# A change to a kernel

A Trainium2 kernel in raw Bass. Each change is traced through the code before it is run; then its result is given, and at the end why.

## The inputs

The reference program's inputs, by name, type and shape:

~~~text
x: float32 [2, 1024, 256]
ctx_1024: float32 [2, 64, 256]
mask_BxSxS2_bk1: bool [2, 1024, 64]
L0_attn_w_q: float32 [16, 256, 64]
L0_attn_w_k: float32 [16, 256, 64]
L0_attn_w_v: float32 [16, 256, 64]
L0_attn_w_o: float32 [1024, 256]
L0_xattn_W_kv: float32 [256, 512]
L0_xattn_b_kv: float32 [512]
L0_xattn_W_q: float32 [256, 256]
L0_xattn_b_q: float32 [256]
L0_xattn_W1: float32 [256, 1024]
L0_xattn_b1: float32 [1024]
L0_xattn_W2: float32 [1024, 256]
L0_xattn_b2: float32 [256]
L0_ffn_Wr: float32 [256, 8]
L0_ffn_br: float32 [8]
L0_ffn_W1: float32 [8, 256, 1024]
L0_ffn_b1: float32 [8, 1024]
L0_ffn_W2: float32 [8, 1024, 256]
L0_ffn_b2: float32 [8, 256]
L1_attn_W_qkv: float32 [256, 768]
L1_attn_b_qkv: float32 [768]
L1_attn_W_proj: float32 [256, 256]
L1_attn_b_proj: float32 [256]
L1_xattn_wq: float32 [256, 256]
L1_xattn_wk: float32 [256, 256]
L1_xattn_wv: float32 [256, 256]
L1_xattn_wo: float32 [256, 256]
L1_ffn_clip_x: float32 [1]
L1_ffn_clip_down: float32 [1]
L1_ffn_w_gate: float32 [704, 256]
L1_ffn_w_up: float32 [704, 256]
L1_ffn_w_down: float32 [256, 704]
~~~

## The kernel

This version passes the check below. Parts that the changes do not touch are left out, as marked.

~~~python
from contextlib import ExitStack
import concourse.bass as bass
from concourse import mybir
F32 = mybir.dt.float32
FR = mybir.dt.float32r
BF = mybir.dt.bfloat16
U8 = mybir.dt.uint8
I32 = mybir.dt.int32
ALU = mybir.AluOpType
ACT = mybir.ActivationFunctionType
AX = mybir.AxisListType
B, S, D, T = 2, 1024, 256, 2048
NT = T // 128
EPS = 1e-5
MAGIC = 12582912.0
IR = [128] * 5 + [64]
C_BK, C_BQ, C_B1, C_MB1, C_LQ, C_LK = 0, 2, 4, 12, 76, 80
SEMAPHORES = ("normed io0 io1 io2 io3 t_xl a_max t_tr a_wp a_pj a_low a_cp a_mhd a_nz a_n a_rw a_exp a_z a_pv a_add a_dn "
              "a_y a_wo a_ve a_yd c_kT c_qe c_vd ident a_vw a_vp a_zero row0 row1 a_s t_xh a_qk a_wr rows c_kv a_vr cols "
              "c_l1 c_l0 c_l2 c_wqs c_q c_s c_sub c_exp c_E c_e0 c_et c_aT c_o c_oh c_ol m_fin m_w2 m_g0 m_a m_gl m_y "
# ... lines 21 to 27 stand in the diff
        self.sem, self.n = sem, 0
    def up(self):
        self.n += 1
        return self.n
def pump(steps, n):
    for _ in range(n):
        while steps:
            try:
                next(steps[0])
                break
            except StopIteration:
                steps.pop(0)
class Work:
    def __init__(self):
        self.parts, self.left = [], 0
    def add(self, steps, n):
        self.parts.append([steps, n])
        self.left += n
    def step(self):
        part = self.parts[0]
        next(part[0])
        part[1] -= 1
        self.left -= 1
        if not part[1]:
            self.parts.pop(0)
def program(nc, A, out):
    ctx = ExitStack()
    with ctx:
        s = {n: ctx.enter_context(nc.semaphore(n)) for n in SEMAPHORES}
        def sb(c, name, shape, dt=F32):
            return c.enter_context(nc.sbuf_tensor(name, shape, dt))
        PS = ctx.enter_context(nc.psum_tensor("PS", [128, 8, 512], F32))
        def mm(e, o, l, r, start, stop, shared=False):
            return e.matmul(o, l, r, start=start, stop=stop, skip_group_check=shared)
        def mm3(e, o, l, r, first, last, shared=False):
            (lh, ll), (rh, rl) = l, r
            mm(e, o, lh, rh, first, False, shared)
            mm(e, o, ll, rh, False, False, shared)
            return mm(e, o, lh, rl, False, last, shared)
        kp = "(k p) n -> p k n"
        ident = sb(ctx, "ident", [128, 128])
        X = sb(ctx, "X", [128, NT, D])
        cols = sb(ctx, "cols", [128, A["cols"].shape[1]])
        st_s = sb(ctx, "st_s", [128, NT, 6])
        st_a = sb(ctx, "st_a", [128, NT, 2])
        st_r = sb(ctx, "st_r", [128, 5, NT])
        c = ExitStack()
        a_V = sb(c, "a_V", [128, 8, 1024])
        QS = [[sb(c, f"a_QS{i}{j}", [128, S], FR) for j in range(2)] for i in range(2)]
        KH = [[sb(c, f"a_KH{i}{j}", [128, S], FR) for j in range(2)] for i in range(2)]
        QM = [[sb(c, f"a_QM{i}{j}", [128, S], FR) for j in range(2)] for i in range(2)]
        KL = [[sb(c, f"a_KL{i}{j}", [128, S], FR) for j in range(2)] for i in range(2)]
        a_sum = [sb(c, f"a_sum{i}", [128, S]) for i in range(4)]
        a_one = sb(c, "a_one", [128, 64])
        a_nm = sb(c, "a_nm", [128, 2, 16])
        a_mh = sb(c, "a_mh", [16, 2, 128], FR)
        sb(c, "a_gap", [128, 32])
        a_Z = sb(c, "a_Z", [128, 8, S])
        N_P = 5
        a_P = sb(c, "a_P", [128, N_P, S])
        a_wo = a_P[:, 3:5, :].rearrange("p a (c n) -> p (a c) n", n=D)
        a_wv = a_P[:, 0:2, :].rearrange("p a (c n) -> p (a c) n", n=512)
        a_wr = sb(c, "a_wr", [128, 512])
        a_wh, a_wl = sb(c, "a_wh", [128, 512], FR), sb(c, "a_wl", [128, 512], FR)
        with ExitStack() as c1:
            a_xh, a_xl = sb(c1, "a_xh", [128, 2, S], FR), sb(c1, "a_xl", [128, 2, S], FR)
        a_wo1 = sb(c, "a_wo1", [128, 8, D])
        c.close()
        rows = sb(ctx, "rows", [128, 5, D])
        ones = sb(ctx, "ones", [128, 128])
        xh, xl = sb(ctx, "xh", [128, 2, T], FR), sb(ctx, "xl", [128, 2, T], FR)
        s_wr = sb(ctx, "s_wr", [128, 512])
        s_wh, s_wl = sb(ctx, "s_wh", [128, 512], FR), sb(ctx, "s_wl", [128, 512], FR)
        s_vh, s_vl = sb(ctx, "s_vh", [128, 512], FR), sb(ctx, "s_vl", [128, 512], FR)
        s_wp = sb(ctx, "s_wp", [128, 2, D])
        V1 = sb(ctx, "s_V", [128, 8, 16, 32])
        cm = ExitStack()
        raw1, raw2 = sb(cm, "m_raw1", [128, 2, 1024]), sb(cm, "m_raw2", [128, 8, D])
        Ws = [dict(w1h=sb(cm, f"m_w1h{i}", [128, 2, 1024], FR), w1l=sb(cm, f"m_w1l{i}", [128, 2, 1024], FR),
                   w2h=sb(cm, f"m_w2h{i}", [128, 8, D], FR), w2l=sb(cm, f"m_w2l{i}", [128, 8, D], FR))
# ... lines 108 to 112 left out
        m_L, m_D, m_G = (sb(cm, f"m_{x}", [128, NT, 8]) for x in ("L", "D", "G"))
        m_sc = sb(cm, "m_sc", [128, 8, NT])
# ... lines 115 to 129 left out
        c_sm = sb(c, "c_sm", [128, 3, NT])
# ... lines 131 to 165 left out
        x_sm = sb(c, "x_sm", [128, 3, 16])
        x_rd = sb(c, "x_rd", [128, 2, 3, 16])
        NE = 6
        x_E = [sb(c, f"x_E{i}", [128, 1024]) for i in range(NE)]
# ... lines 170 to 176 left out
        f_cl = sb(c, "f_cl", [128, 2])
        f_s4 = sb(c, "f_s4", [128, 2])
        f_s1 = sb(c, "f_s1", [128, 12])
        f_xq = sb(c, "f_xq", [128, 2, T], BF)
        f_Xr = [sb(c, f"f_Xr{i}", [128, D]) for i in range(3)]
        f_H = sb(c, "f_H", [128, 6, T])
        f_sil = [sb(c, f"f_sil{i}", [128, 512]) for i in range(2)]
# ... lines 184 to 188 left out
        def norm_steps(e, own, tiles, waits):
# ... lines 190 to 192 left out
            for j in tiles:
                if j in waits:
                    e.wait_ge(*waits[j])
                e.bn_stats(st_s[:, j, :], X[:, j, :]).then_inc(own.sem, 1)
# ... lines 197 to 204 left out
            e.tensor_scalar(v1, var, EPS, None, ALU.add).then_inc(own.sem, 1)
# ... lines 206 to 212 left out
            e.tensor_scalar(r0.bitcast(I32), t1.bitcast(I32), -1.0, 1597463007.0, ALU.mult, ALU.add).then_inc(own.sem, 1)
# ... lines 214 to 219 left out
            for _ in range(3):
# ... lines 221 to 229 left out
                e.scalar_tensor_tensor(r0, t2, 1.5, r0, ALU.add, ALU.mult).then_inc(own.sem, 1)
                t = own.up()
                yield
            for j in tiles:
                e.wait_ge(own.sem, t)
                e.tensor_scalar(X[:, j, :], X[:, j, :], st_a[:, j, 0:1], st_r[:, 0, j:j + 1],
# ... lines 236 to 248 left out
        def pe_l0(e):
            def turned(b):
                for i in range(4):
# ... lines 252 to 258 left out
                    for j in range(2):
                        for k in range(2):
                            t = e.transpose(PS[:, 4 + i % 2, k * 256 + j * 128:k * 256 + (j + 1) * 128],
                                            X[:, j0 + j, k * 128:(k + 1) * 128], ident[:, :])
# ... lines 263 to 512 left out
        def dve_l0(e, own):
# ... lines 514 to 533 left out
            def maximum(n, m):
# ... lines 535 to 539 left out
                e.tensor_reduce(a_nm[:, n % 2, 8 * a + i:8 * a + i + 1], PS[:, bk:bk + 2, :], AX.XY, ALU.max,
                                negate=True).then_inc(s["a_max"], 1)
            def inverse(n, half, bk):
                for c in range(2):
                    r = PS[:, bk, c * 256:c * 256 + 256]
                    e.wait_ge(s["a_dn"], 2 * n + half + 1)
                    e.reciprocal(r, r).then_inc(own.sem, 1)
# ... lines 547 to 553 left out
            def out_tile(b, jj):
                e.wait_ge(s["a_y"], jj + 1)
                e.scalar_tensor_tensor(X[:, jj, :], X[:, jj, :], 2.0, PS[:, Y_B[b][jj % 4], 0:256],
                                       ALU.mult, ALU.add).then_inc(s["a_yd"], 1)
# ... lines 558 to 566 left out
            for b in range(B):
# ... lines 568 to 570 left out
                if b:
                    for j in range(8):
                        out_tile(0, j)
                        if j % 4 == 3:
                            pump([norm(j - 3)], 99)
                for x in range(N_G):
# ... lines 577 to 585 left out
                    if x >= 16 and t in (8, 9, 13, 14):
                        pump([quotient], 2 if t in (8, 13) else 1)
# ... lines 588 to 595 left out
                for half in range(2):
                    pump([inverse(n0 + 7, half, half)], 3)
            e.wait_ge(s["rows"], 16)
            e.wait_ge(s["c_kv"], 2)
            e.tensor_tensor(c_v[:, :], PS[:, 7, 0:256], rows[:, 0, :], ALU.add).then_inc(s["c_vd"], 1)
            for j in range(8, 12):
                out_tile(1, j)
            pump([norm(8)], 99)
            softmax = context_softmax(e, own, 0, 7)
            for j in range(12, 16):
                out_tile(1, j)
                if j in (13, 14):
                    pump([softmax], 2 if j == 13 else 3)
            slow = [norm(12)]
            for g in range(2):
                for m in range(2):
                    pump(slow, 7)
                    context_out_low(e, g, m, 2 + m)
        def pool_l0(e):
# ... lines 615 to 644 left out
            for b in range(B):
                value_weights(b)
                weights(8 * b + 1)
                for x in range(N_G):
                    g, n, k = N_G * b + x, 8 * b + x // 16, x % 8
                    if k:
# ... lines 651 to 656 left out
                        e.tensor_tensor(o[:, :], a_P[:, (g - 1) % N_P, :] if k == 1 else o[:, :], a_P[:, g % N_P, :],
                                        ALU.add).then_inc(s["a_add"], 1)
                    if x % 16 == 7 and n % 8 < 7 and n + 2 < 16:
                        weights(n + 2)
        def sp_l0(e):
            def tokens(g):
                e.dma_start(X[:, 4 * g:4 * g + 4, :], xv[:, 4 * g:4 * g + 4, :]).then_inc(s[f"io{g}"], 16)
# ... lines 664 to 724 left out
        for g in range(4):
            n = 50 + 30 * (g // 2) + 4 * (g % 2)
            at(n, "gates turned", g)
            at(n + 1, "gated bias", g, 0)
            at(n + 2, "gated bias", g, 1)
# ... lines 730 to 734 left out
        count, before = {"m_b7": 0, "m_gT": 0}, ("c_ol", 8)
        for n in sorted(plan):
            for what in plan[n]:
                if what[0] in ("turn", "logits", "gates turned", "gated bias"):
# ... lines 739 to 749 left out
        def context_tokens(e, i, bk):
            e.wait_ge(s["normed"], 2 * i + 2)
            for j in range(2):
                for k in range(2):
                    t = e.transpose(PS[:, bk, k * 256 + j * 128:k * 256 + (j + 1) * 128],
                                    X[:, 2 * i + j, k * 128:(k + 1) * 128], ident[:, :])
# ... lines 756 to 784 left out
        def context_query_out(e, g, m, bk):
            e.wait_ge(s["c_q"], 2 * g + m + 1)
            e.activation(c_qT[:, m, (g % 2) * 512:(g % 2) * 512 + 512], PS[:, bk, :], ACT.Identity,
                         bias=cols[:, C_BQ + m:C_BQ + m + 1]).then_inc(s["c_qe"], 1)
# ... lines 789 to 795 left out
        def context_softmax(e, own, b, bk):
# ... lines 797 to 800 left out
            e.tensor_reduce(mx, ps, AX.X, ALU.max).then_inc(own.sem, 1)
# ... lines 802 to 807 left out
            e.tensor_reduce(su, e8, AX.X, ALU.add).then_inc(own.sem, 1)
# ... lines 809 to 811 left out
            e.reciprocal(rc, su).then_inc(own.sem, 1)
# ... lines 813 to 840 left out
        def pe_rest(e):
# ... lines 842 to 877 left out
            for n in range(max(plan) + 1):
# ... lines 879 to 913 left out
                for what in plan.get(n, []):
# ... lines 915 to 918 left out
                    if what[0] == "turn":
# ... lines 920 to 922 left out
                        for i in range(2):
                            for k in range(2):
                                t = e.transpose(PS[:, 7, k * 256 + i * 128:k * 256 + (i + 1) * 128],
                                                X[:, j + i, k * 128:(k + 1) * 128], ident[:, :])
# ... lines 927 to 947 left out
        def act_rest(e):
            e.wait_ge(s["cols"], 16)
            e.wait_ge(s["c_kv"], 1)
            for m in range(2):
                ins = e.activation(c_kT[:, m, :], PS[:, 6, m * 128:(m + 1) * 128], ACT.Identity,
                                   bias=cols[:, C_BK + m:C_BK + m + 1])
# ... lines 954 to 971 left out
            for n in range(max(plan) + 1):
                if n < N_SEQ:
# ... lines 974 to 979 left out
                    e.activation(m_gh[r][:, :], PS[:, 4 + n % 3, :], func, bias=cols[:, bcol:bcol + 1]).then_inc(s["m_gh"], 1)
                    if n >= R_M:
                        e.wait_ge(s["m_gl"], n - R_M + 1)
                    e.activation(m_g0[r][:, :], PS[:, 4 + n % 3, :], func, bias=cols[:, bcol:bcol + 1]).then_inc(s["m_g0"], 1)
# ... lines 984 to 998 left out
        def gate_steps(e, own, h):
# ... lines 1000 to 1012 left out
            e.tensor_reduce(v(MX), l, AX.X, ALU.max).then_inc(own.sem, 1)
# ... lines 1014 to 1027 left out
            for i in range(-1, 26):
                if 0 <= i < 25:
# ... lines 1030 to 1034 left out
                    e.tensor_tensor(v(TM), v(LO), v(DM), ALU.add).then_inc(own.sem, 1)
# ... lines 1036 to 1046 left out
                e.tensor_reduce(v(SU), dd, AX.X, ALU.add).then_inc(own.sem, 1)
# ... lines 1048 to 1054 left out
                elif i < 25:
# ... lines 1056 to 1064 left out
                    e.tensor_tensor(v(LO), v(LO), v(DH), ALU.add).then_inc(own.sem, 1)
# ... lines 1066 to 1068 left out
            e.reciprocal(v(GG), v(SU)).then_inc(own.sem, 1)
# ... lines 1070 to 1078 left out
        def dve_rest(e, own):
            e.memset(ones[:, :], 1.0)
            softmax = context_softmax(e, own, 1, 3)
            def early(what):
                if what[0] == "tokens":
                    context_tokens_low(e, what[1], what[2])
                elif what[0] == "scores":
                    pump([softmax], 2)
                elif what[0] == "out":
                    context_out_low(e, what[1], what[2], what[3])
            slow, gates, gated, held, xat = Work(), Work(), set(), [], {}
            def finish(jb):
                ex, g = jobs[jb]
                e.wait_ge(s["m_y"], 8 * jb + 8)
                for q in range(4):
                    j = 4 * g + q
                    ps = PS[:, 2 * (jb % 2) + q // 2, (q % 2) * 256:(q % 2) * 256 + 256]
                    if ex < 0:
                        e.wait_ge(s["c_xb"], j + 1)
                        e.tensor_tensor(X[:, j, :], ps, X[:, j, :], ALU.add).then_inc(s["m_fin"], 1)
                    else:
# ... lines 1100 to 1102 left out
                        e.scalar_tensor_tensor(X[:, j, :], ps, m_G[:, j, ex:ex + 1], X[:, j, :],
                                               ALU.mult, ALU.add).then_inc(s["m_fin"], 1)
                    xat[j] = (s["m_fin"], 4 * jb + q + 1)
            for n in range(max(plan) + 1):
# ... lines 1107 to 1122 left out
                if n == 7:
                    pump([softmax], 3)
                for what in plan.get(n, []):
                    if what[0] == "norm":
                        tiles = range(4 * what[2], 4 * what[2] + 4)
                        slow.add(norm_steps(e, own, tiles, {j: xat[j] for j in tiles}), 25)
# ... lines 1129 to 1135 left out
                    elif what[0] == "logits":
                        g = what[1]
                        e.wait_ge(s["m_p7"], b7_pe[what])
                        e.tensor_tensor(m_L[:, 4 * g:4 * g + 4, :], PS[:, 7, 0:32].rearrange("p (j n) -> p j n", n=8),
                                        rows[:, 4, 0:8].unsqueeze(1).to_broadcast([128, 4, 8]), ALU.add).then_inc(s["m_b7"], 1)
                    elif what[0] == "gated bias":
# ... lines 1142 to 1145 left out
                        e.tensor_tensor(X[:, j:j + 2, :], PS[:, 7, :].rearrange("p (q n) -> p q n", q=2), X[:, j:j + 2, :],
                                        ALU.add).then_inc(s["m_b7"], 1)
                        xat[j] = xat[j + 1] = (s["m_b7"], b7[what][1])
                    elif what[0] == "gates":
                        gates.add(gate_steps(e, own, what[1]), N_GATE)
                for i in range(10 if slow.left else 7 if 0 in gated else 9):
                    if slow.left:
                        slow.step()
                    if gates.left and (i % 2 == 0 or not slow.left):
                        gates.step()
                        if gates.left % N_GATE == 0:
                            gated.add(len(gated))
        def pool_rest(e):
# ... lines 1159 to 1188 left out
            for j in range(NT):
                e.wait_ge(s["t_xl"], 8 + j // 2 + 1)
                e.tensor_tensor(X[:, j, :], X[:, j, :], rows[:, 1, :], ALU.add).then_inc(s["c_xb"], 1)
# ... lines 1192 to 1276 left out
        def turned(e, i, bk):
            for j in range(2):
                for k in range(2):
                    t = e.transpose(PS[:, bk, k * 256 + j * 128:k * 256 + (j + 1) * 128],
                                    X[:, 2 * i + j, k * 128:(k + 1) * 128], ident[:, :])
# ... lines 1282 to 1417 left out
        def act_l1a(e):
            def proj(g, u, bk):
# ... lines 1420 to 1423 left out
                e.activation(TQK[g % 2][qk][0][:, cs], PS[:, bk, :], ACT.Identity,
                             bias=cols[:, cc:cc + 1]).then_inc(s["s_hi"], 1)
# ... lines 1426 to 1464 left out
        def round_steps(e, own, ks):
            for k in ks:
# ... lines 1467 to 1477 left out
                e.tensor_reduce(mx, ap, AX.X, ALU.max, apply_absolute_value=True).then_inc(own.sem, 1)
# ... lines 1479 to 1485 left out
                e.reciprocal(iv, sc).then_inc(s["f_iv"], 1)
                yield
                if k >= 12:
# ... lines 1489 to 1491 left out
                    e.tensor_scalar(ap, ap, -128.0, MAGIC, ALU.max, ALU.add).then_inc(s["f_qv"], 1)
# ... lines 1493 to 1502 left out
        def add(e, jj, bk):
            return e.tensor_tensor(X[:, jj:jj + 2, :], PS[:, bk, :].rearrange("p (a n) -> p a n", a=2), X[:, jj:jj + 2, :], ALU.add)
        def dve_l1a(e, own):
            def low(g, u, bk):
# ... lines 1507 to 1509 left out
                return e.scalar_tensor_tensor(lo[:, cs], PS[:, bk, :], cols[:, cc:cc + 1], hi[:, cs].bitcast(F32),
                                              ALU.add, ALU.subtract)
            def values(kt, n, bk):
                shape = dict(a=n, h=16)
                return e.tensor_tensor(V1[:, kt:kt + n, :, 0:16],
                                       PS[:, bk, 0:256 * n].rearrange("p (a h n) -> p a h n", **shape),
                                       rows[:, 2, :].rearrange("p (h n) -> p h n", h=16).unsqueeze(1).to_broadcast([128, n, 16, 16]),
                                       ALU.add)
# ... lines 1518 to 1523 left out
            slow, late = [], []
            def natural(x, half):
# ... lines 1526 to 1529 left out
                e.tensor_reduce(nm2[:, n % 2, i, half:half + 1], PS[:, bank["natural", z], :], AX.X, ALU.max,
                                negate=True).then_inc(s["s_nr"], 1)
                if z % 16 == 15:
# ... lines 1533 to 1535 left out
                    e.tensor_reduce(s_nm[:, n % 2, :], nm2[:, n % 2, :, :], AX.X, ALU.min).then_inc(s["s_red"], 1)
            def piece(what):
                if what[0] == "norm":
                    tiles = range(what[1], what[1] + 4)
                    slow.append(norm_steps(e, own, tiles, {j: (s["s_b7"], n_b7["project", j - j % 2]) for j in tiles}))
# ... lines 1541 to 1546 left out
                elif what[0] == "inverse":
# ... lines 1548 to 1551 left out
                    e.reciprocal(Zd[0:top, g % 2, c0:c0 + n], Zd[0:top, g % 2, c0:c0 + n]).then_inc(s["s_b7"], 1)
                elif what[0] == "own":
# ... lines 1554 to 1556 left out
                    e.reciprocal(s_zi[:, h % 2, :], s_zt[:, h % 2, :]).then_inc(s["s_b7"], 1)
                else:
# ... lines 1559 to 1573 left out
                    else:
                        e.wait_ge(s["s_xb"], what[1] + 2)
                        t = add(e, what[1], bank[what])
                    t.then_inc(s["s_b7"], 1)
            for u in range(N_R):
                x = 2 * u
                if u == 6:
                    slow.append(round_steps(e, own, range(12)))
# ... lines 1582 to 1588 left out
                pump(slow, 4)
# ... lines 1590 to 1596 left out
            pump(slow, 99)
# ... lines 1598 to 1610 left out
        def pool_l1a(e):
            for j in range(NT):
                who, n = b7["turn", 1, j // 4, (j % 4) // 2]
                e.wait_ge(s[who], n)
                e.tensor_tensor(X[:, j, :], X[:, j, :], rows[:, 3, :], ALU.add).then_inc(s["s_xb"], 1)
            for u in range(N_K // 2):
# ... lines 1617 to 1661 left out
                if u in (6, 18):
                    for k in range(6):
# ... lines 1664 to 1668 left out
                        e.tensor_scalar(ap, ap, -128.0, MAGIC, ALU.max, ALU.add).then_inc(s["f_qp"], 1)
# ... lines 1670 to 1737 left out
        FT, N_C = {}, NT + 8
# ... lines 1739 to 1743 left out
        for x in range(7, N_C):
            if 0 <= x - 5 < NT and (x - 5) % 4 == 3:
# ... lines 1746 to 1748 left out
            if 0 <= x - 7 < NT and (x - 7) % 2:
                for i in (x - 8, x - 7):
                    o_free["project", i], last_on[6 + i % 2] = last_on[6 + i % 2], ("x_res", i + 1)
# ... lines 1752 to 1757 left out
        def pe_l1x(e):
# ... lines 1759 to 1772 left out
            for x in range(N_C):
                j = x - 5
                if 0 <= j < NT and j % 4 == 3:
# ... lines 1776 to 1786 left out
                if 0 <= j < NT and j % 2:
# ... lines 1788 to 1798 left out
                if 0 <= j < NT:
                    e.wait_ge(s["x_n"], j + 1)
                    for p in range(8):
# ... lines 1802 to 1806 left out
                        t = e.transpose(PS[:, 4 + p // 4, (p % 4) * 128:(p % 4 + 1) * 128],
                                        x_E[j % NE][:, p * 128:(p + 1) * 128], ident[:, :])
                        if p % 4 == 3:
                            t.then_inc(s["x_t"], 1)
                j = x
                if j < NT:
                    b, s0, cs = j // 8, 2 * (j % 2), slice(j * 128, j * 128 + 128)
                    e.wait_ge(s["x_ql"], 2 * (j // 4) + 2)
                    if j % 8 == 0:
                        e.wait_ge(s[f"x_K{b}"], 6)
                    if j >= 2:
                        e.wait_ge(s["x_ex"], j - 1)
                    elif j == 0:
                        e.wait_ge(s["x_pl"], 7)
                        for bk in range(2):
                            who, v = last_use[bk][1]
                            e.wait_ge(s[who], v)
                    else:
                        e.wait_ge(s["s_exp"], N_K)
                    ms = slice((j % 8) * 128, (j % 8) * 128 + 128)
                    for m in range(2):
                        mm3(e, PS[:, s0 + m, :], (xh[:, m, cs], xl[:, m, cs]), (x_Kh[b][m], x_Kl[b][m]), True, False)
                        t = mm(e, PS[:, s0 + m, :], x_mT[:, ms], x_neg[b], False, True)
                    t.then_inc(s["x_s"], 1)
                if x in (2, 3):
                    for i in (2 * x - 4, 2 * x - 3):
                        e.wait_ge(s["s_zm"], 7 + i // 2)
                        if i >= 2:
                            e.wait_ge(s["s_b7"], n_e7 + i - 1)
                        else:
                            who, v = (("s_za", NH), last_use[7][1])[i]
                            e.wait_ge(s[who], v)
                        project(e, 8 + 2 * i, 6 + i % 2).then_inc(s["s_p7"], 1)
                if x == 6:
                    for i in range(4, 8):
                        e.wait_ge(s["normed"], 48 + 2 * i + 2)
                        if i >= 6:
                            e.wait_ge(s["t_xl"], 16 + i - 1)
                        else:
                            e.wait_ge(s["s_b7"], n_e7 + i - 1)
                        turned(e, i, 6 + i % 2).then_inc(s["t_tr"], 1)
                if x in QUERY:
                    g = QUERY[x]
                    e.wait_ge(s["t_xl"], 24)
                    for m in range(2):
                        if g == 3:
                            who, v = o_free["query", g, m]
                            e.wait_ge(s[who], v)
                        t = query(e, g, m, 6 + m)
                    t.then_inc(s["x_q"], 1)
                for i, n in enumerate(FT.get(x, [])):
                    who, v = o_free["turned", n]
                    e.wait_ge(s[who], v)
                    f_turned(n, 6 + i % 2)
        def act_l1x(e):
            done = Count(s["x_fp"])
            def f_turned(n, bk):
                i, r = divmod(n, 6)
                w = IR[r]
                e.wait_ge(s["x_fp"], done.up())
                if i < 2:
                    dst = f_wT[i][:, :, r * 128:r * 128 + w]
                    src = PS[:, bk, 0:256].rearrange("p (k n) -> p k n", k=2)[:, :, 0:w]
                else:
                    dst, src = f_dT[0:w, r, :], PS[0:w, bk, 0:256]
                e.activation(dst, src, ACT.Copy, bias=-MAGIC).then_inc(s["x_ft"], 1)
            for x in range(N_C):
                if x == 7:
                    for i in range(4, 8):
                        turned_high(e, i, 6 + i % 2)
                if x - 1 in QUERY:
                    g = QUERY[x - 1]
                    e.wait_ge(s["x_q"], g - 1)
                    for m in range(2):
                        query_high(e, g, m, 6 + m)
                j = x - 5
                if 0 <= j < NT and j % 4 == 3:
                    g = j // 4
                    if g >= 2:
                        e.wait_ge(s["x_o"], 4 * (g - 1))
                    for m in range(2):
                        e.wait_ge(s["x_z"], 2 * g + m + 1)
                        e.activation(x_zT[g % 2][:, m, :], PS[:, 6 + m, :], ACT.Copy).then_inc(s["x_zT"], 1)
# ... lines 1890 to 1903 stand in the diff
                    g, q = divmod(j, 4)
                    if q == 0 and g >= 2:
                        e.wait_ge(s["x_z"], 2 * g - 2)
                    for k in range(2):
                        e.wait_ge(s["x_t"], 2 * j + k + 1)
                        e.activation(x_PT[g % 2][:, 4 * k:4 * k + 4, q * 128:q * 128 + 128],
                                     PS[:, 4 + k, :].rearrange("p (a n) -> p a n", a=4), ACT.Copy).then_inc(s["x_ev"], 1)
                for i, n in enumerate(FT.get(x, [])):
                    f_turned(n, 6 + i % 2)
        def dve_l1x(e, own):
            slow, quiet = [], [round_steps(e, own, range(12, 14))]
            def norm_and_max(tiles):
                yield from norm_steps(e, own, tiles, {j: (s["x_res"], j + 1) for j in tiles})
                for j in tiles:
                    e.wait_ge(s["normed"], 64 + j + 1)
                    e.tensor_reduce(f_am[:, j:j + 1], X[:, j, :], AX.X, ALU.max,
                                    apply_absolute_value=True).then_inc(s["f_max"], 1)
                    yield
            for x in range(N_C):
                if x > 2:
                    pump(quiet, 4)
                if x in (3, 4):
                    for i in (2 * x - 6, 2 * x - 5):
                        e.wait_ge(s["s_p7"], n_p7 + i + 1)
                        e.wait_ge(s["s_xb"], NT)
# ... lines 1929 to 1935 stand in the diff
                if x - 1 in QUERY:
                    for m in range(2):
                        query_low(e, QUERY[x - 1], m, 6 + m)
                j = x - 7
                if 0 <= j < NT and j % 2:
                    for i in (j - 1, j):
                        e.wait_ge(s["x_o"], i + 1)
                        e.tensor_tensor(X[:, i, :], PS[:, 6 + i % 2, 0:256], X[:, i, :], ALU.add).then_inc(s["x_res"], 1)
                j = x
                if j < NT:
                    e.wait_ge(s["x_s"], j + 1)
                    if j >= 3:
# ... lines 1948 to 1959 stand in the diff
        def pool_l1x(e):
            for x in range(N_C):
                j = x - 2
                if 0 <= j < NT:
                    e3 = x_E[j % NE][:, :].rearrange("p (h n) -> p h n", h=16)
                    e.wait_ge(s["x_rcp"], j + 1)
                    e.tensor_tensor(e3, e3, x_rd[:, 1, j % 3, :].unsqueeze(2).to_broadcast([128, 16, 64]),
                                    ALU.mult).then_inc(s["x_n"], 1)
                if x == 0:
                    e.wait_ge(s["s_b7"], n_b7["own", 31])
                    for q in range(2):
                        e.wait_ge(s[f"s_zd{q}"], 128 * 16)
                    for half in range(2):
                        z = Zs[1][:, 1, half * 512:half * 512 + 512]
                        e.tensor_tensor(z, z, Zd[:, 1, half * 512:half * 512 + 512], ALU.mult).then_inc(s["s_zm"], 1)
        def pe_l1f(e):
            for k in range(2):
                e.wait_ge(s["f_dv"], k + 1)
                t = mm(e, PS[:, 2, k * 128:(k + 1) * 128], ones[:, :], f_dg[:, k, :], True, True)
            t.then_inc(s["f_sp"], 1)
            for j in range(NT):
                bk = 3 + (j // 2) % 2
                e.wait_ge(s["f_xr"], j + 1)
                if j % 2 == 0 and j >= 4:
                    e.wait_ge(s["f_xq"], j // 2 - 1)
                for k in range(2):
                    t = e.transpose(PS[:, bk, k * 256 + (j % 2) * 128:k * 256 + (j % 2) * 128 + 128],
                                    f_Xr[j % 3][:, k * 128:(k + 1) * 128], ident[:, :])
                t.then_inc(s["f_xt"], 1)
            for n in range(24):
                g, r = divmod(n, 6)
                w, cs, b0 = IR[r], slice(g * 512, g * 512 + 512), 2 * (n % 4)
                if r == 0:
                    e.wait_ge(s["f_xq"], 2 * g + 2)
                if n == 0:
                    e.wait_ge(s["x_ft"], 18)
                if n == 1:
                    e.wait_ge(s["f_dv"], 3)
                if n in (1, 2):
                    e.wait_ge(s["f_xq"], 8)
                if n >= 4:
                    e.wait_ge(s["f_h" if n % 2 else "f_up"], (n - 4) // 2 + 1)
                for i in range(2):
                    for k in range(2):
                        t = mm(e, PS[0:w, b0 + i, :], f_wT[i][:, k, r * 128:r * 128 + w], f_xq[:, k, cs], k == 0, k == 1)
                t.then_inc(s["f_gu"], 1)
            for j in range(NT):
                if j % 4 == 0:
                    e.wait_ge(s["f_hq"], 6 * (j // 4) + 6)
                if j >= 4:
                    e.wait_ge(s["f_y"], j - 3)
                for r in range(6):
                    t = mm(e, PS[:, 2 * (j % 4), 0:256], f_Hq[0:IR[r], r, j * 128:(j + 1) * 128], f_dT[0:IR[r], r, :],
                           r == 0, r == 5)
                t.then_inc(s["f_yp"], 1)
        def act_l1f(e):
            e.wait_ge(s["f_cl"], 16)
            e.activation(f_s4[:, :], f_cl[:, :], ACT.Exp, scale=-1.0).then_inc(s["f_e4"], 1)
            for j in range(1, NT, 2):
                e.wait_ge(s["f_xt"], j + 1)
                e.activation(f_xq[:, :, (j - 1) * 128:(j + 1) * 128],
                             PS[:, 3 + (j // 2) % 2, :].rearrange("p (k n) -> p k n", k=2), ACT.Copy,
                             bias=-MAGIC).then_inc(s["f_xq"], 1)
            e.wait_ge(s["f_dv"], 4)
            for n in range(24):
                g, r = divmod(n, 6)
                w, b0 = IR[r], 2 * (n % 4)
                e.wait_ge(s["f_gu"], n + 1)
                if n >= 2:
                    e.wait_ge(s["f_h" if n % 2 else "f_hp"], (n - 2) // 2 + 1)
                e.activation(f_sil[n % 2][0:w, :], PS[0:w, b0, :], ACT.Silu,
                             scale=f_sg[0:w, r:r + 1]).then_inc(s["f_sil"], 1)
                if r % 2 == 0:
                    e.activation(f_H[0:w, r, g * 512:g * 512 + 512], PS[0:w, b0 + 1, :], ACT.Copy,
                                 scale=f_sg[0:w, 6 + r:7 + r]).then_inc(s["f_up"], 1)
            for g in range(4):
                cs = slice(g * 512, g * 512 + 512)
                for r in (0, 2, 3, 4, 5):
                    e.wait_ge(s["f_hr"], 5 * g + (0, 2, 3, 4, 5).index(r) + 1)
                    e.activation(f_Hq[0:IR[r], r, cs], f_H[0:IR[r], r, cs], ACT.Copy, bias=-MAGIC).then_inc(s["f_hq"], 1)
                e.wait_ge(s["f_hpr"], 2 * g + 2)
                e.activation(f_Hq[:, 1, cs], f_H[:, 1, cs], ACT.Copy, bias=-MAGIC).then_inc(s["f_hq"], 1)
        def dve_l1f(e, own):
            e.wait_ge(s["f_e4"], 1)
            e.tensor_scalar(f_s4[:, :], f_s4[:, :], 1.0, 127.0, ALU.add, ALU.mult).then_inc(own.sem, 1)
            e.wait_ge(own.sem, own.up())
            e.reciprocal(f_s4[:, :], f_s4[:, :]).then_inc(own.sem, 1)
            s4 = own.up()
            for k in range(2):
                e.wait_ge(s["f_iv"], 13 + k)
                e.tensor_scalar(f_dg[:, k, :], ident[:, :], f_ws[:, 1, 12 + k:13 + k], None, ALU.mult).then_inc(s["f_dv"], 1)
            e.wait_ge(s["f_sp"], 1)
            e.tensor_copy(f_sd[:, :], PS[:, 2, 0:256]).then_inc(s["f_dv"], 1)
            def scale_of(amax, k):
                o = 4 * k
                e.tensor_reduce(f_s1[:, o:o + 1], amax, AX.X, ALU.max).then_inc(s["f_sm"], 1)
# ... lines 2056 to 2059 left out
                e.reciprocal(f_s1[:, o + 3:o + 4], f_s1[:, o + 2:o + 3]).then_inc(s["f_s1"], 1)
                e.wait_ge(s["f_s1"], k + 1)
            e.wait_ge(s["f_max"], NT)
            scale_of(f_am[:, 0:NT], 0)
            e.tensor_scalar(f_sg[:, :], f_ws[:, 1, 0:12], f_s1[:, 2:3], None, ALU.mult).then_inc(s["f_dv"], 1)
            for j in range(NT):
                r = j % 3
                if j >= 3:
                    e.wait_ge(s["f_xt"], j - 2)
                e.tensor_scalar(f_Xr[r][:, :], X[:, j, :], f_s1[:, 3:4], 127.0, ALU.mult, ALU.min).then_inc(own.sem, 1)
                e.wait_ge(own.sem, own.up())
                e.tensor_scalar(f_Xr[r][:, :], f_Xr[r][:, :], -128.0, MAGIC, ALU.max, ALU.add).then_inc(s["f_xr"], 1)
            e.memset(f_am[:, 16:40], 0.0).then_inc(own.sem, 1)
            e.wait_ge(own.sem, own.up())
            def maximum(n):
                g, r = divmod(n, 6)
                w, cs = IR[r], slice(g * 512, g * 512 + 512)
                e.wait_ge(s["f_h" if n % 2 else "f_hp"], n // 2 + 1)
                return e.tensor_reduce(f_am[0:w, 16 + n:17 + n], f_H[0:w, r, cs], AX.X, ALU.max,
                                       apply_absolute_value=True)
            for n in range(24):
                g, r = divmod(n, 6)
                w, b0 = IR[r], 2 * (n % 4)
                if r % 2:
                    e.wait_ge(s["f_sil"], n + 1)
                    e.scalar_tensor_tensor(f_H[0:w, r, g * 512:g * 512 + 512], PS[0:w, b0 + 1, :], f_sg[0:w, 6 + r:7 + r],
                                           f_sil[n % 2][0:w, :], ALU.mult, ALU.mult).then_inc(s["f_h"], 1)
# ... lines 2087 to 2091 left out
            for g in range(4):
                cs = slice(g * 512, g * 512 + 512)
                for rs in ((0, 2), (3, 4), (5,)):
# ... lines 2095 to 2099 left out
                    for r in rs:
                        h = f_H[0:IR[r], r, cs]
                        e.wait_ge(own.sem, at_[r])
                        e.tensor_scalar(h, h, -128.0, MAGIC, ALU.max, ALU.add).then_inc(s["f_hr"], 1)
            e.tensor_scalar(f_sd[:, :], f_sd[:, :], f_s1[:, 6:7], None, ALU.mult).then_inc(own.sem, 1)
            e.wait_ge(own.sem, own.up())
            slow = []
            for j in range(NT):
                e.wait_ge(s["f_yp"], j + 1)
                e.tensor_tensor(f_yt[j % 2][:, :], PS[:, 2 * (j % 4), 0:256], f_sd[:, :], ALU.mult).then_inc(s["f_y"], 1)
                e.wait_ge(s["f_y"], j + 1)
                e.tensor_tensor(X[:, j, :], X[:, j, :], f_yt[j % 2][:, :], ALU.add).then_inc(s["f_res"], 1)
                pump(slow, 8)
                if j % 4 == 3:
                    tiles = range(j - 3, j + 1)
                    slow.append(norm_steps(e, own, tiles, {i: (s["f_res"], i + 1) for i in tiles}))
            pump(slow, 99)
        def pool_l1f(e):
            def across(k):
                e.wait_ge(s["f_sm"], k + 1)
# ... lines 2120 to 2122 left out
            for n in range(0, 24, 2):
                g, r = divmod(n, 6)
                h = f_H[0:IR[r], r, g * 512:g * 512 + 512]
                e.wait_ge(s["f_up"], n // 2 + 1)
                e.tensor_tensor(h, h, f_sil[n % 2][0:IR[r], :], ALU.mult).then_inc(s["f_hp"], 1)
            across(1)
            e.wait_ge(s["f_s1"], 2)
            for g in range(4):
                h = f_H[:, 1, g * 512:g * 512 + 512]
                e.tensor_scalar(h, h, f_s1[:, 7:8], 127.0, ALU.mult, ALU.min).then_inc(s["f_hpr"], 1)
                e.wait_ge(s["f_hpr"], 2 * g + 1)
                e.tensor_scalar(h, h, -128.0, MAGIC, ALU.max, ALU.add).then_inc(s["f_hpr"], 1)
        def sp_l1f(e):
            e.wait_ge(s["normed"], 80)
            e.dma_start(f_cl[:, :], A["f_clip"].partition_broadcast(128)).then_inc(s["f_cl"], 16)
            for g in range(4):
                e.wait_ge(s["normed"], 80 + 4 * g + 4)
                e.dma_start(ov[:, 4 * g:4 * g + 4, :], X[:, 4 * g:4 * g + 4, :]).then_inc(s[f"io{g}"], 16)
# ... lines 2141 to 2238 left out
~~~

## The check

Each version is built for the chip and then run in the instruction-level simulator with its race detector on. The run must end, and the outputs must be finite and agree with the reference within bounds. A version can fail by a data race, a semaphore race, a deadlock, NaN or inf, wrong values, a read of memory that it has not written, or a refusal by the build. The simulator fills memory that was never written with NaN and refuses most reads of bytes that still belong to an earlier tile. The race detector takes semaphore waits and drains, with what follows from them, as order. Queue order serves between TensorE's matmuls and transposes, except in the row-tile case below; on another engine it does not order a compute instruction's write after an earlier compute instruction's read, whatever the distance. It also counts as data races, when nothing orders them, two engines on one PSUM bank and 32-partition quadrant, reads included; two matmuls from different row tiles of one tiling mode into one bank and quadrant; and two Pool instructions in which different Q7 cores both read or both write the same 16 partitions, the cores being counted from each operand's start partition. A wait on an engine's compute instruction covers its earlier compute instructions. Most reads of SBUF or PSUM bytes last written under another tensor's name are refused, padding included.

## Change 1, to the kernel above

~~~diff
--- before.py
+++ after.py
@@ -21,7 +21,7 @@
               "m_gate m_p7 m_gh m_h7 m_gT c_xb m_b7 m_r1 m_w1 m_r2 s_wrl s_w s_z1 s_wpl s_g0 s_g1 s_g2 s_g3 s_n s_exp s_i "
               "s_st s_b7 s_za s_pv s_red x_lk x_lv x_pl s_zm s_p7 s_ip x_qh s_hi s_zd0 s_zd1 s_mhd f_l0 f_l1 f_iv f_qv "
               "x_ql s_nr s_xb x_lq x_lh x_K0 x_K1 x_lm f_qp x_fp x_ev x_z x_lo x_zT x_o x_n x_t x_ex x_s x_q x_ft x_mx "
-              "x_rcp x_res f_max f_dv f_sp f_xr f_xq f_xt f_h f_gu f_hq f_y f_yp f_cl f_e4 f_sil f_up f_hr f_hpr f_sm "
+              "x_res f_max x_rcp f_dv f_sp f_xr f_xq f_xt f_h f_gu f_hq f_y f_yp f_cl f_e4 f_sil f_up f_hr f_hpr f_sm "
               "f_par f_s1 f_res f_hp dve").split()
 class Count:
     def __init__(self, sem):
@@ -1890,14 +1890,12 @@
                 j = x - 1
                 if 0 <= j < NT:
                     e.wait_ge(s["x_mx"], j + 1)
-                    if j >= 3:
-                        e.wait_ge(s["x_rcp"], j - 2)
                     if j >= NE:
                         e.wait_ge(s["x_t"], 2 * (j - NE) + 2)
                     for h in range(16):
                         t = e.activation(x_E[j % NE][:, h * 64:h * 64 + 64],
                                          PS[:, 2 * (j % 2) + h // 8, (h % 8) * 64:(h % 8) * 64 + 64], ACT.Exp,
-                                         bias=x_sm[:, j % 3, h:h + 1], accum_out=x_rd[:, 0, j % 3, h:h + 1])
+                                         bias=x_sm[:, j % 3, h:h + 1])
                     t.then_inc(s["x_ex"], 1)
                 j = x - 4
                 if 0 <= j < NT:
@@ -1929,7 +1927,18 @@
                         add(e, 8 + 2 * i, 6 + i % 2).then_inc(s["s_b7"], 1)
                     tiles = range(4 * x - 4, 4 * x)
                     slow.append(norm_steps(e, own, tiles, {j: (s["s_b7"], n_e7 + 1 + (j - 8) // 2) for j in tiles}))
-                pump(slow, 14 if x < 7 else 11 if x < N_C - 1 else 99)
+                j = x - 2
+                if 0 <= j < NT:
+                    e.wait_ge(s["x_ex"], j + 1)
+                    e.tensor_reduce(x_rd[:, 0, j % 3, :], x_E[j % NE][:, :].rearrange("p (h n) -> p h n", h=16),
+                                    AX.X, ALU.add).then_inc(own.sem, 1)
+                    t = own.up()
+                    pump(slow, 2)
+                    if j >= 3:
+                        e.wait_ge(s["x_n"], j - 2)
+                    e.wait_ge(own.sem, t)
+                    e.reciprocal(x_rd[:, 1, j % 3, :], x_rd[:, 0, j % 3, :]).then_inc(s["x_rcp"], 1)
+                pump(slow, 12 if x < 7 else 9 if x < N_C - 1 else 99)
                 if x == 7:
                     for i in range(4, 8):
                         turned_low(e, i, 6 + i % 2)
@@ -1948,12 +1957,6 @@
                         e.wait_ge(s["x_ex"], j - 2)
                     e.tensor_reduce(x_sm[:, j % 3, :], PS[:, 2 * (j % 2):2 * (j % 2) + 2, :].rearrange("p a (h n) -> p (a h) n", n=64),
                                     AX.X, ALU.max, negate=True).then_inc(s["x_mx"], 1)
-                j = x - 2
-                if 0 <= j < NT:
-                    e.wait_ge(s["x_ex"], j + 1)
-                    if j >= 3:
-                        e.wait_ge(s["x_n"], j - 2)
-                    e.reciprocal(x_rd[:, 1, j % 3, :], x_rd[:, 0, j % 3, :]).then_inc(s["x_rcp"], 1)
                 if x >= 7 and (x - 7) % 4 == 3:
                     slow.append(norm_and_max(list(range(x - 10, x - 6))))
             pump(slow, 99)
~~~

### Trace

1. The diff, hunk by hunk.
 - `SEMAPHORES`: `x_rcp` moves one line position. The set and number of names stay the same.
 - `act_l1x`: Exp drops `wait_ge(x_rcp, j-2)` and `accum_out=x_rd[:, 0, j % 3, h]`. It still writes `x_E[j % 6]` and increments `x_ex`.
 - `dve_l1x`, early block at j = x-2: wait `x_ex` >= j+1, reduce `x_E` into `x_rd[:, 0, j % 3, :]` with an increment of `own.sem`, pump 2, wait `x_n`, wait `own.sem`, reciprocal into plane 1 with an increment of `x_rcp`. Later pumps go from 14/11 to 12/9.
 - `dve_l1x`, late block: the old wait and reciprocal are removed.

2. Names and counters. Every semaphore comes from one dictionary, and `x_rcp` is still present. It goes up once per j, 16 times in all. The remaining printed waiter is Pool, `x_rcp` >= j+1. The reorder closes at once.

3. Legality of the new reduce. `x_E[j % NE]` is [128,1024] F32 in SBUF, viewed as [128,16,64]. Reducing over X gives [128,16], and `x_rd[:, 0, j % 3, :]` is [128,16] F32 out of [128,2,3,16]. VectorE reduces along the free dimension, so operand, shape and dtype fit. No PSUM bank is touched. `NE`=6 gives the same slot index as the writer: j=0 slot 0, j=7 slot 1, j=15 slot 3.

4. Is `x_E` fully written before the read? The 16 activations fill columns 0..1023 and the last one increments `x_ex`. A wait on it covers the earlier fifteen. For j=0, DVE at x=2 waits `x_ex` >= 1; for j=15, at x=17, it waits 16. The read is ordered.

5. Can Pool overwrite `x_E` in place while the reduce reads it? Pool waits `x_rcp` >= j+1, incremented by the reciprocal. The reciprocal follows `e.wait_ge(own.sem, t)`, with t the reduce's count. Pool is therefore ordered after the reduce. ACT refilling the slot at j+6 waits `x_t` >= 2j+2; those transposes waited `x_n` >= j+1, which came after `x_rcp`. This closes as well.

6. Does the same-engine read after write, reduce then reciprocal, have a semaphore? The Trainium skill's VectorE page says the drain does not make such a pair safe. Here the wait on `own.sem` >= t stands between them. The two pumped steps may raise `own.sem` above t, but all its increments come from DVE in emission order, so reaching t includes the reduce. `quiet` and `slow` interleave on the same counter in this loop already, each step pairing its increment with `own.up()` where printed, for example the `r0` update. The other norm increments stand in omitted lines.

7. Write after read on plane 0, the place where ACT's removed wait stood. Reduce j overwrites slot j % 3, which reciprocal j-3 read on the same queue, and DVE order is no cover. Take j=3 at x=5: the reduce waits `x_ex` >= 4. Exp 3 waited `x_mx` >= 4, the max emitted at x=3. In the new order, reciprocal 1 (x=3) stands before that max, and reciprocal 0 (x=2) is earlier still. The chain reciprocal 0, max 3, Exp 3, reduce 3 orders it. For j=15, `x_mx` >= 16 comes from x=15, after reciprocal 13, hence after reciprocal 12. Closed by `e.wait_ge(s["x_mx"], j + 1)` in ACT.

8. Plane 1: reciprocal j overwrites what Pool read for j-3. `wait_ge(x_n, j-2)` moved with the reciprocal and precedes it: j=3 waits 1, j=15 waits 13. The bias buffer `x_sm[:, j % 3, :]` keeps its `x_ex` >= j-2 wait before each max. The removed `x_rcp` wait served neither.

9. First use of plane 0 moves from ACT to DVE, at an address that earlier tensors may have used. DVE's first write follows `x_ex` >= 1, so it inherits whatever order Exp 0 had, ACT's own earlier instructions included.

10. Does the earlier `x_ex` wait make a cycle? DVE at x now needs Exp x-2, in ACT trip x-1, before it issues `turned_low`, `query_low`, the residual and max x. Exp x-2 needs `x_mx` x-1 from DVE trip x-2, and scores x-2. At x=2: Exp 0 needs max 0 and scores 0. Max 1 was emitted at x=1. Scores 2 need only `x_ex` >= 1 beyond the `x_ql` wait that scores 0 already passed. At x=17: Exp 15 needs max 15.

11. Trip 7 is tightest. PE at x=6 turns i=4..7, and i=6, i=7 wait `t_xl` >= 21 and 22, made by DVE's `turned_low` at x=7. DVE first needs `x_ex` >= 6, Exp 5 in ACT trip 6. ACT's `turned_high` is in trip 7, behind Exp 5. Exp 5 needs scores 5 (PE trip 5) and max 5 (DVE trip 5), so it does not need the blocked turn. ACT trip 5 also evacuates j=1, waiting `x_t` >= 4. The transpose block stands before the x == 6 turn block in PE's trip, whichever j its omitted lines give. No cycle there.

12. DVE at x=8 waits Exp 6 in ACT trip 7, behind `turned_high`, whose turns are freed by DVE trip 7. ACT trip x-1 may also wait on `x_z` and `x_q`: a query comes from PE trip x-2 and a z from PE trip x-1, ahead of the project there. The residual that DVE makes at x is needed by neither in the printed order. The z block's own waits and the values of `QUERY` are omitted.

13. Were enough norm steps issued before `turned_low` at x=7, where i=7 needs `normed` >= 64? A four-tile norm takes 25 steps, by the `slow.add(..., 25)` count, so 50 are owed. The pumps from x=3 to x=6 give 4 x (2+12) = 56, the appended work standing before the new pump. That is the same 56 as formerly, enough before x=7 adds 2+9.

14. For x=18..22 the extra 2 are absent, giving 9 steps instead of 11. `norm_and_max` over four tiles has about 29 steps. The set added at the end of x=18 gets 36 over x=19..22; the set from x=22 meets the 99 at x=23 and the final `pump(slow, 99)`. Outside `norm_and_max` itself, nothing in the printed l1x waits on those values.

15. Values. The sum of 64 fp32 exponentials is the same quantity that the accumulator gave. The reduce reads them before Pool scales them, so the denominator is right.

16. Weighing. No fault was found. The riskiest new access is the reduce's overwrite of `x_rd[:, 0, j % 3, :]` without ACT's old wait, closed by `x_mx`, then `x_ex`, with reciprocals now ahead of the max. The remaining risk is the earlier `x_ex` wait meeting an omitted bank wait. The forecast is that the version should pass.

Verdict before the run: it passes the check (chance of passing: 88 in 100).

### Result

The version passed the check.

## Why change 1 passed

A near version failed with a data race:

~~~text
RaceCondition: Single-core race (core 0)
READ(x_rd) without proper synchronization with prior op WRITE(x_rd) which is DVE instruction #2506, but this READ is only synchronized with DVE instructions through #2503.
Prior Instruction I-25876 : DVE TensorReduce wait:S[x_ex]>=1 out=[dt.float32@x_rd_set:[[96, 128], [1, 16]]] in=[dt.float32@x_E0_set:[[1024, 128], [64, 16], [1, 64]]] op=AluOpType.add axis=AxisListType.X 
Current Instruction I-25877 : DVE Reciprocal out=[dt.float32@x_rd_set+48:[[96, 128], [1, 16]]] in=[dt.float32@x_rd_set:[[96, 128], [1, 16]]]  update:S[x_rcp]++1
~~~

From that version to this one:

~~~diff
--- before.py
+++ after.py
@@ -1928,5 +1928,16 @@
                     tiles = range(4 * x - 4, 4 * x)
                     slow.append(norm_steps(e, own, tiles, {j: (s["s_b7"], n_e7 + 1 + (j - 8) // 2) for j in tiles}))
-                pump(slow, 14 if x < 7 else 11 if x < N_C - 1 else 99)
+                j = x - 2
+                if 0 <= j < NT:
+                    e.wait_ge(s["x_ex"], j + 1)
+                    e.tensor_reduce(x_rd[:, 0, j % 3, :], x_E[j % NE][:, :].rearrange("p (h n) -> p h n", h=16),
+                                    AX.X, ALU.add).then_inc(own.sem, 1)
+                    t = own.up()
+                    pump(slow, 2)
+                    if j >= 3:
+                        e.wait_ge(s["x_n"], j - 2)
+                    e.wait_ge(own.sem, t)
+                    e.reciprocal(x_rd[:, 1, j % 3, :], x_rd[:, 0, j % 3, :]).then_inc(s["x_rcp"], 1)
+                pump(slow, 12 if x < 7 else 9 if x < N_C - 1 else 99)
                 if x == 7:
                     for i in range(4, 8):
@@ -1947,11 +1958,4 @@
                     e.tensor_reduce(x_sm[:, j % 3, :], PS[:, 2 * (j % 2):2 * (j % 2) + 2, :].rearrange("p a (h n) -> p (a h) n", n=64),
                                     AX.X, ALU.max, negate=True).then_inc(s["x_mx"], 1)
-                j = x - 2
-                if 0 <= j < NT:
-                    e.wait_ge(s["x_ex"], j + 1)
-                    if j >= 3:
-                        e.wait_ge(s["x_n"], j - 2)
-                    e.tensor_reduce(x_rd[:, 0, j % 3, :], x_E[j % NE][:, :].rearrange("p (h n) -> p h n", h=16), AX.X, ALU.add)
-                    e.reciprocal(x_rd[:, 1, j % 3, :], x_rd[:, 0, j % 3, :]).then_inc(s["x_rcp"], 1)
                 if x >= 7 and (x - 7) % 4 == 3:
                     slow.append(norm_and_max(list(range(x - 10, x - 6))))
~~~

Change 1 moves the sum of each exponential tile from ACT's `accum_out` to a DVE `tensor_reduce`, so the denominator in `x_rd` plane 0 is now written and read on one engine. It could most easily have broken between that reduce and the reciprocal after it. The reduce carries `.then_inc(own.sem, 1)`, `t = own.up()` keeps its count, and `e.wait_ge(own.sem, t)` stands before `e.reciprocal`.

The near version issued the two back to back in the late block, with no increment on the reduce and no wait between them. Its message shows this for the first tile (`wait:S[x_ex]>=1`, `x_E0_set`). Reciprocal I-25877 reads `x_rd`, which TensorReduce I-25876 (DVE instruction #2506) wrote, and is synchronized only through #2503. The reciprocal's output offset 48 is plane 1, since each plane holds 3 x 16 elements.

The deciding rule is in the message and in the Trainium skill's VectorE page: on VectorE, queue order and the automatic drain after each op do not make a same-engine read after write safe.

Plane 0's overwrite also stays ordered without ACT's old `x_rcp` wait, and would from the late block too. Reciprocal j-3 precedes max j, and `x_mx`, Exp j and `x_ex` lead from there to reduce j. `x_n` still guards plane 1.

On a chip. No chip run of this version is shown, and a pass in the simulator leaves that open.

The trace in hindsight. The forecast was right. Step 6 decided it: it found the reduce-to-reciprocal pair and the `own.sem` wait that the near version lacks. Step 7 rightly closed the overwrite of plane 0; for j=15, `x_mx` >= 16 follows reciprocal 13. One slip has no effect: step 1 says that `x_rcp` moves one line position, but it moves two names along within its line. Recounted: i=6 and i=7 wait `t_xl` >= 21 and 22; four trips of 14 give 56 against 50 norm steps; x=19 to 22 give 36 against 29. Step 6 rests in part on unprinted norm increments, step 9 on the order Exp 0 had, steps 11 and 12 on unprinted transpose, projection and query lines. The pass settles these doubts for the checker: no deadlock and no race on first use of plane 0. Step 16 named plane 0's overwrite as riskiest; the near run shows the read after write instead.

To carry over. When an accumulator output is replaced by a separate reduction on the engine that consumes it, check that before the consumer stands a wait for an increment of the reduction or of a later compute instruction of that engine, or a wait that follows from such a one through another engine, or an explicit drain. Then check that each overwrite of the sum's slot still follows its last read once the old engine's wait is gone.
